# A change to a kernel

A Trainium2 kernel in raw Bass. Each change is traced through the code before it is run; then its result is given, and at the end why.

## The inputs

From the reference program:

~~~python
kernel_name = 'mk_gnn_resnorm_d2_gnn_r64_2a4d6d'
~~~

The reference program's inputs, by name, type and shape:

~~~text
x: float32 [512, 512]
src: int32 [16384]
dst: int32 [16384]
edge_attr_8: float32 [16384, 8]
edge_type_2: int32 [16384]
L0_gnn_Wq: float32 [512, 512]
L0_gnn_bq: float32 [512]
L0_gnn_Wk: float32 [512, 512]
L0_gnn_bk: float32 [512]
L0_gnn_Wv: float32 [512, 512]
L0_gnn_bv: float32 [512]
L0_gnn_Wo: float32 [512, 512]
L0_gnn_bo: float32 [512]
L0_gnn_ln1_g: float32 [512]
L0_gnn_ln1_b: float32 [512]
L0_gnn_ln2_g: float32 [512]
L0_gnn_ln2_b: float32 [512]
L0_gnn_W1: float32 [512, 1024]
L0_gnn_b1: float32 [1024]
L0_gnn_W2: float32 [1024, 512]
L0_gnn_b2: float32 [512]
L1_gnn_basis1: float32 [30, 512, 512]
L1_gnn_att1: float32 [2, 30]
L1_gnn_gate_w1: float32 [2, 512, 1]
L1_gnn_root1: float32 [512, 512]
L1_gnn_bias1: float32 [512]
L1_gnn_basis2: float32 [30, 512, 512]
L1_gnn_att2: float32 [2, 30]
L1_gnn_gate_w2: float32 [2, 512, 1]
L1_gnn_root2: float32 [512, 512]
L1_gnn_bias2: float32 [512]
~~~

## The kernel

This version passes the check below. Parts that the changes do not touch are left out, as marked.

~~~python
from contextlib import ExitStack
import concourse.bass as bass
from concourse import mybir
F32, BF16, F16 = mybir.dt.float32, mybir.dt.bfloat16, mybir.dt.float16
I32, U32 = mybir.dt.int32, mybir.dt.uint32
ALU = mybir.AluOpType
ACT = mybir.ActivationFunctionType
AX = mybir.AxisListType.X
RMAX = bass.bass_isa.ReduceOp.max
P = 128
N = 512
C = 512
NC = C // P
H = 8
D = C // H
HID = 1024
NH = HID // P
EDGES = 16384
EC = EDGES // P
TYPES = 2
BASES = 30
EPS = 1e-5
QKV_BANKS = (0, 1, 2, 3, 6, 7)
SCALE = 1.0 / 8.0
BIN = 16
NBIN = N // BIN
GROUP = 2 * P
NS = 192
PAIRS = NS // 2
FIELDS = 15
FIRST_SLOTS = 16
FIRST = 24
SLOT_TURN, TILED = 16, 32
NM = H + TYPES
UW = 3 * H + TYPES
HI_W, LO_W = NM * BIN, H * BIN
RHS_W = UW * BIN
GROUPS = 4
BP = GROUPS * BASES
TILE_ROWS = 4
TILES = C // GROUPS // TILE_ROWS
RING = 4
NO_EDGE = 2.0 ** 100
TINY = 1e-37
STEPS = H * NC
EXP_LAG, VALUE_LAG = 5, 7
ADDED0, MM0, TILE0, EV0 = 4, 4, RING, 2
COLS = ["L0_gnn_ln1_g", "L0_gnn_ln1_b", "L0_gnn_bq", "L0_gnn_bk", "L0_gnn_ln2_g", "L0_gnn_ln2_b", "L0_gnn_b1"]
ROWS = ["L0_gnn_bv", "L0_gnn_bo", "L0_gnn_b2", "L1_gnn_bias1", "L1_gnn_bias2"]
def span(start, end, step):
    return start, end - step + 1, step
def build(nc, x, src, dst, etype, attr, cols, rows, wq, wk, wv, wo, w1, w2, basis, att, gates, roots, out):
    edge_rows = nc.dram_tensor("edge_rows", (NS * P, FIELDS), F32).ap()
    w_rows = nc.dram_tensor("w_rows", (2, TYPES * GROUPS, P, C), F32).ap()
    ctx = ExitStack()
    with ctx:
        def sb(name, shape, dt=F32):
            return ctx.enter_context(nc.sbuf_tensor(name, shape, dt))
        def sem(name):
            return ctx.enter_context(nc.semaphore(name))
# ... lines 61 to 63 left out
        q_t = qk[:, 0:H * N].rearrange("p (h n) -> p h n", h=H)
        k_t, heads_t = (qk[:, a * N:(a + NC) * N].rearrange("p (c n) -> p c n", c=NC) for a in (H, H + NC))
        v1 = sb("v1", [P, NC, H // 2, 3, D])
        x0 = sb("x0", [P, NC, C])
# ... lines 68 to 92 left out
        ps = ctx.enter_context(nc.psum_tensor("ps", [P, 8, 512], F32))
        def carve(base, start, shape, dt=F32):
            n = 1
            for s in shape:
                n *= s
            size = n * (2 if dt in (BF16, F16) else 4) // 4
            v = base[:, start:start + size]
            v = v if dt == F32 else v.bitcast(dt)
            if len(shape) == 2:
                v = v.rearrange("p (a b) -> p a b", a=shape[0])
            elif len(shape) == 3:
                v = v.rearrange("p (a b c) -> p a b c", a=shape[0], b=shape[1])
            return v, start + size
# ... lines 106 to 140 left out
        edges_b = edges.rearrange("p s f -> p (s f)").bitcast(BF16).rearrange("p (s f) -> p s f", s=NS + 2)
        targets, at = carve(pool_mem, at, [4, N], BF16)
        rhs, at = carve(pool_mem, at, [4, RHS_W], BF16)
        in_bin, at = carve(pool_mem, at, [NS, BIN], BF16)
# ... lines 145 to 147 left out
        inv_sum, at = carve(pool_mem, at, [N])
        none_t, none = probs, ring[:, 3, :].rearrange("p (c n) -> p c n", c=NC)
        row4 = wrows[:, :, :, :].rearrange("p a b n -> p (a b) n")
        wo_sb = ring[:, 0, :].rearrange("p (c n) -> p c n", c=NC)
        w1_sb = ring[:, 1:3, :].rearrange("p a n -> p (a n)").rearrange("p (c n) -> p c n", c=NC)
        w2_sb, root_a, w_a = mats[:, :, 0:2], mats[:, :, 2], mats[:, :, 3:5]
# ... lines 154 to 157 left out
        gate_rows, at = carve(pool_mem, at, [2 * TYPES, C])
        y, y_t, g1_out, g1_t = z2, z2_t, x1, heads_t
        assert at <= 7200
        src_in, edges_in, attr_in, x_in, small_in = sem("src_in"), sem("edges_in"), sem("attr_in"), sem("x_in"), sem("small_in")
# ... lines 162 to 169 left out
        pmax_ready, top_ready, weight_ready = sem("pmax_ready"), sem("top_ready"), sem("weight_ready")
        bins_read, bq_ready = sem("bins_read"), sem("bq_ready")
        cnt_ready, cnt_mm, idx_ready, fields_ready = sem("cnt_ready"), sem("cnt_mm"), sem("idx_ready"), sem("fields_ready")
        src_lo_ready, dve_fields = sem("src_lo_ready"), sem("dve_fields")
        staged, stage_go = sem("staged"), sem("stage_go")
        scattered = [sem(f"scattered{i}") for i in range(2)]
        sorted_in = sem("sorted_in")
        var_ready, std_ready = sem("var_ready"), sem("std_ready")
        z_ready, z_mm, z_ev = sem("z_ready"), sem("z_mm"), sem("z_ev")
        qk_mm, qk_ev, v_mm, v_ev = sem("qk_mm"), sem("qk_ev"), sem("v_mm"), sem("v_ev")
        in_bin_ready = sem("in_bin_ready")
        target_ready = sem("target_ready")
        rhs_ready, slot_mm, slot_added = sem("rhs_ready"), sem("slot_mm"), sem("slot_added")
        none_ready, none_mm, none_ev = sem("none_ready"), sem("none_mm"), sem("none_ev")
        score_mm, max_ready, exp_done = sem("score_mm"), sem("max_ready"), sem("exp_done")
        exp_mm, prob_done, value_mm, head_done = (sem(n) for n in (
            "exp_mm", "prob_done", "value_mm", "head_done"))
        late_in, wo_in, w1_in, w2_in = sem("late_in"), sem("wo_in"), sem("w1_in"), sem("w2_in")
        wa_in, wb_in = sem("wa_in"), sem("wb_in")
        x1_mm, gates_in = sem("x1_mm"), sem("gates_in")
        z2_ready, z2_mm, z2_ev = sem("z2_ready"), sem("z2_mm"), sem("z2_ev")
        h1_mm, h1_ev, x2_mm = sem("h1_mm"), sem("h1_ev"), sem("x2_mm")
        y_ready, y_mm, y_ev = sem("y_ready"), sem("y_mm"), sem("y_ev")
        gate_ready, gate_ev = sem("gate_ready"), sem("gate_ev")
        msg_mm, msg_ev, agg_mm = sem("msg_mm"), sem("msg_ev"), sem("agg_mm")
        g1_ready, g1_mm, g1_ev = sem("g1_ready"), sem("g1_mm"), sem("g1_ev")
        out_ready, out_done = sem("out_ready"), sem("out_done")
        n_consts, early_consts = 11, 6
        def edge_fields(eng, e, done, base, last):
            hi, types, mid, lo = (fields_b[:, e, 4 + a:4 + b] for a, b in (
                (0, H), (H, H + TYPES), (H + TYPES, 2 * H + TYPES), (2 * H + TYPES, UW)))
            eng.tensor_copy(fields[:, e, 0:1].rearrange("p e f -> p (e f)"), dst_i[:, e]).then_inc(done, 1)
            eng.tensor_copy(fields[:, e, 1:2].rearrange("p e f -> p (e f)"), src_lo[:, e]).then_inc(done, 1)
            first, second = (types[:, :, t:t + 1].rearrange("p e f -> p (e f)") for t in range(TYPES))
            eng.tensor_scalar(first, typ_i[:, e], 0.0, None, ALU.is_equal).then_inc(done, 1)
            eng.tensor_tensor(mid, weight_f[:, e], hi, ALU.subtract).then_inc(done, 1)
            eng.wait_ge(done, base + 4)
            eng.tensor_scalar(second, first, -1.0, 1.0, ALU.mult, ALU.add).then_inc(done, 1)
            eng.tensor_tensor(weight_f[:, e], weight_f[:, e], hi, ALU.subtract).then_inc(done, 1)
            eng.wait_ge(done, base + 6)
            eng.tensor_tensor(lo, weight_f[:, e], mid, ALU.subtract).then_inc(last, 1)
        block = ctx.enter_context(nc.Block())
        @block.sync
        def _(sp):
            sp.dma_start(src_i, src).then_inc(src_in, 16)
            sp.dma_start(attr_sb, attr).then_inc(attr_in, 16)
            sp.dma_start(dst_i, dst).then_inc(edges_in, 16)
            sp.dma_start(typ_i, etype).then_inc(edges_in, 16)
            for layer in range(2):
                rows_of = basis[layer].rearrange("b (g i) o -> (b g) (i o)", g=GROUPS)
                to = w_rows[layer].rearrange("g (m j) o -> g m j o", j=TILE_ROWS)
                def load_tiles(m):
                    for k in range(RING):
                        sp.wait_ge(basis_mm, m + (layer * TILES + k + 1))
                        sp.dma_start(ring[0:BP, k, :], rows_of[:, bass.ds((m + k) * (TILE_ROWS * C), TILE_ROWS * C)])\
                          .then_inc(basis_in[k], 16)
                def store_rows(m):
                    for half in range(2):
                        sp.wait_ge(basis_ev, m + (layer * TILES + 2 * half + 2 + EV0))
                        for j in range(TILE_ROWS):
                            sp.dma_start(to[:, bass.ds(m + 2 * half, 2), j, :],
                                         wrows[32 * j:32 * j + TYPES * GROUPS, half, :, :]).then_inc(w_out[half], 16)
                load_tiles(0)
                with sp.Fori(*span(RING, TILES, RING)) as m:
                    load_tiles(m)
                    store_rows(m - RING)
                store_rows(TILES - RING)
            sp.wait_ge(basis_mm, 2 * TILES + TILE0)
            sp.dma_start(wo_sb, wo.rearrange("(c p) n -> p c n", p=P)).then_inc(wo_in, 16)
            sp.dma_start(w1_sb, w1.rearrange("(c p) n -> p c n", p=P)).then_inc(w1_in, 16)
            for i in range(2):
                sp.wait_ge(w_out[i], 16 * 4 * (TILES // 2))
            sp.dma_start(row4, rows[1:5, :].unsqueeze(0).to_broadcast([P, 4, C])).then_inc(late_in, 16)
            sp.wait_ge(prob_done, 2 * NC)
            for c in range(NC):
                sp.dma_start(w2_sb[:, c], w2[2 * P * c:2 * P * (c + 1), :].rearrange("(k p) n -> p k n", p=P)).then_inc(w2_in, 16)
            for layer, (w_to, root_to, w_done) in enumerate(((w_a, root_a, wa_in), (w_b, root_b, wb_in))):
                sp.wait_ge(prob_done, (5, 8)[layer] * NC)
                for c in range(NC):
                    sp.dma_start(w_to[:, c], w_rows[layer].rearrange("(t c) p n -> p c t n", t=TYPES)[:, c]).then_inc(w_done, 16)
                sp.dma_start(root_to, roots[layer].rearrange("(c p) n -> p c n", p=P)).then_inc(w_done, 16)
            sp.wait_ge(head_done, H)
            sp.dma_start(gate_rows, gates.unsqueeze(0).to_broadcast([P, 2 * TYPES, C])).then_inc(gates_in, 16)
            for c in range(NC):
                sp.wait_ge(out_ready, c + 1)
                sp.dma_start(out[c * P:(c + 1) * P, :], g1_out[:, c, :]).then_inc(out_done, 16)
            sp.wait_ge(out_done, 16 * NC)
        @block.gpsimd
        def _(pool):
            pool.iota(iota_bin[:, :], [[1, NBIN]], base=0, channel_multiplier=0,
                      allow_small_or_imprecise_dtypes=True).then_inc(bin_const, 1)
            pool.memset(ones[:, :], 1.0).then_inc(consts, 1)
            pool.memset(ident[:, :], 0.0).then_inc(consts, 1)
            pool.iota(group_diff[:, :, :], [[0, TYPES], [-1, GROUPS]], base=0, channel_multiplier=1).then_inc(consts, 1)
# ... lines 264 to 277 left out
            pool.wait_ge(pool_done, 1)
            pool.tensor_scalar(bias_top, bias_top, -1.0, None, ALU.mult).then_inc(top_ready, 1)
            pool.wait_ge(edges_in, 32)
            pool.wait_ge(src_lo_ready, 1)
# ... lines 282 to 294 left out
            def scatter(j, half, turn, n):
                if turn is not None:
                    pool.wait_ge(scattered[half], turn)
                pool.tensor_copy(stage_idx[:, half, :], edge_idx[:, bass.ds(j, 8)]).then_inc(staged, 1)
                pool.tensor_copy(stage_row[:, half, :, :], fields[:, bass.ds(j, 8), :]).then_inc(staged, 1)
                pool.wait_ge(staged, n)
                pool.sem_inc(stage_go, 1)
                for k in range(8):
                    pool.indirect_dma_start(
                        out=edge_rows, out_offset=bass.IndirectOffsetOnAxis(ap=stage_idx[:, half, k:k + 1], axis=0),
                        in_=stage_row[:, half, k, :], in_offset=None).then_inc(scattered[half], 16)
            for half in range(2):
                scatter(8 * half, half, None, 2 * half + 2)
            scatter(16, 0, 8 * 16, 6)
            pool.wait_ge(idx_ready, 2)
            pool.wait_ge(fields_ready, 1)
            scatter(24, 1, 8 * 16, 8)
            with pool.Fori(*span(32, EC, 16)) as j:
                for half in range(2):
                    scatter(j + 8 * half, half, j * 8, j // 4 + (2 * half + 2))
            for i in range(2):
                pool.wait_ge(scattered[i], EC // 2 * 16)
            pool.dma_start(edges[:, 0:NS, :], edge_rows.rearrange("(p s) f -> p s f", s=NS)).then_inc(sorted_in, 16)
            def rhs_slots(start, end):
                with pool.Fori(*span(start, end, 4)) as s:
                    for k in range(4):
                        pool.wait_ge(slot_mm, s + (k + 1))
                        factors = edges_b[:, bass.ds(s + k, 1), 4:4 + UW].rearrange("p s a -> p (s a)")
                        pool.tensor_tensor(
                            rhs[:, k, :].rearrange("p (a r) -> p a r", r=BIN), factors.unsqueeze(2).to_broadcast([P, UW, BIN]),
                            in_bin[:, bass.ds(s + k, 1), :].to_broadcast([P, UW, BIN]), ALU.mult).then_inc(rhs_ready, 1)
            pool.wait_ge(in_bin_ready, 1)
            rhs_slots(0, FIRST_SLOTS)
            pool.wait_ge(in_bin_ready, 2)
            rhs_slots(FIRST_SLOTS, NS)
        @block.scalar
        def _(act):
            act.dma_start(att_sb[:, :, :], att).then_inc(small_in, 16)
            act.dma_start(colv[:, :], cols).then_inc(small_in, 16)
            act.dma_start(x0[:, :, :], x.rearrange("(c p) n -> p c n", p=P)).then_inc(x_in, 16)
            act.dma_start(bv_row, rows[0:1, :].to_broadcast([P, C])).then_inc(small_in, 16)
            for i, w in enumerate((wq, wk, wv)):
                act.dma_start(wqkv[:, i], w.rearrange("(c p) n -> p c n", p=P)).then_inc(wqkv_in, 16)
            act.sem_inc(basis_ev, EV0)
            def roots_of_variance(n):
                for c in range(NC):
                    act.wait_ge(var_ready, NC * n + c + 1)
                    act.activation(rstd[:, c:c + 1], rstd[:, c:c + 1], ACT.Sqrt).then_inc(std_ready, 1)
            def basis_rows(half, n, turn):
                if turn is not None:
                    act.wait_ge(w_out[half], turn)
                for k in range(2):
                    act.wait_ge(basis_mm, n + (k + 1 + TILE0))
                    act.activation(wrows[:, half, k, :], ps[:, 4 + k, :], ACT.Copy).then_inc(basis_ev, 1)
            act.wait_ge(attr_in, 16)
            act.wait_ge(top_ready, 1)
# ... lines 351 to 353 left out
            act.wait_ge(weight_ready, H)
            act.activation(fields_b[:, :, 4:4 + H], weight_f, ACT.Copy).then_inc(weight_ready, 1)
            for half in range(2):
                basis_rows(half, 2 * half, None)
            roots_of_variance(0)
            act.wait_ge(small_in, 48)
# ... lines 360 to 365 left out
            for g in range(3 * NC):
                kind, m = divmod(g, NC)
                bank = QKV_BANKS[g % len(QKV_BANKS)]
                if kind < 2:
                    act.wait_ge(qk_mm, g + 1)
                if kind == 0:
                    for e in range(2):
                        own = slice(D * e, D * e + D)
                        act.activation(q_t[own, 2 * m + e, :], ps[own, bank, :], ACT.Identity, scale=-SCALE,
                                       bias=bq_scaled[own, m:m + 1]).then_inc(qk_ev, 1)
                elif kind == 1:
                    act.activation(k_t[:, m, :], ps[:, bank, :], ACT.Identity, bias=colv[:, 12 + m:13 + m]).then_inc(qk_ev, 1)
                n = RING + 2 * g
                basis_rows(g % 2, n, 64 * (n // RING))
            with act.Fori(*span(TILES - RING, 2 * TILES, 4)) as m:
                for half in range(2):
                    basis_rows(half, m + 2 * half, m * 16)
            for c in range(NC):
                act.wait_ge(none_mm, NC)
                act.activation(none[:, c, :], ps[:, c, :], ACT.Copy).then_inc(none_ev, 1)
            for k in range(STEPS):
                h, r = divmod(k, NC)
                act.wait_ge(max_ready, k + 1)
                if h >= 2:
                    act.wait_ge(exp_mm, NC * (h - 1))
                act.activation(exps[:, h % 2, r, :], ps[:, r, :], ACT.Exp, scale=-1.0,
                               bias=neg_max[:, h, r:r + 1]).then_inc(exp_done, 1)
            roots_of_variance(1)
            act.wait_ge(z2_mm, NC)
            for c in range(NC):
                act.activation(z2_t[:, c, :], ps[:, c, :], ACT.Identity, scale=colv[:, 16 + c:17 + c],
                               bias=colv[:, 20 + c:21 + c]).then_inc(z2_ev, 1)
            for m in range(NH):
                act.wait_ge(h1_mm, m + 1)
                act.activation(h1_t[:, m, :], ps[:, 4 + m % 4, :], ACT.Silu, bias=colv[:, 24 + m:25 + m]).then_inc(h1_ev, 1)
            roots_of_variance(2)
            for layer in range(2):
                to, done, ev = ((y_t, y_mm, y_ev), (g1_t, g1_mm, g1_ev))[layer]
                act.wait_ge(done, NC)
                for c in range(NC):
                    act.activation(to[:, c, :], ps[:, 4 + c, :], ACT.Copy).then_inc(ev, 1)
                act.wait_ge(gate_ready, layer + 1)
                act.activation(gate[:, :, :], gate_dot[:, :, :], ACT.Sigmoid).then_inc(gate_ev, 1)
                act.wait_ge(gate_ev, layer + 1)
                for g in range(TYPES * NC):
                    t, c = divmod(g, NC)
                    act.wait_ge(msg_mm, TYPES * NC * layer + g + 1)
                    act.activation(msgs[:, t, c, :], ps[:, 4 + c, :], ACT.Copy,
                                   scale=gate[:, c, t:t + 1]).then_inc(msg_ev, 1)
            roots_of_variance(3)
        @block.vector
        def _(dve):
            count = [0]
            def step(ins):
                count[0] += 1
                ins.then_inc(dve_done, 1)
                dve.wait_ge(dve_done, count[0])
# ... lines 423 to 435 left out
            dve.wait_ge(attr_in, 16)
            dve.tensor_reduce(bias_max[:, :], attr_sb.rearrange("p e h -> p h e"), AX, ALU.max).then_inc(pmax_ready, 1)
            dve.wait_ge(cnt_mm, 1)
            step(dve.tensor_scalar(bin_pairs_i[:, :], ps[:, 7, NBIN:2 * NBIN], float(GROUP - 1), None, ALU.add))
# ... lines 440 to 445 left out
            def edge_places(e, n):
                here = places[:, :, 0:n]
                step(dve.tensor_tensor(here, running[:, :, e], bin_off.unsqueeze(2).to_broadcast([P, NBIN, n]), ALU.add))
                step(dve.tensor_tensor(here, here, onehot_bin[:, :, e], ALU.mult))
                step(dve.tensor_reduce(pos[:, e], here.rearrange("p b e -> p e b"), AX, ALU.add))
                step(dve.tensor_copy(pos_i[:, e], pos[:, e]))
                step(dve.tensor_scalar(pos_lo[:, e], pos_i[:, e], P - 1, None, ALU.bitwise_and))
                step(dve.tensor_scalar(pos_hi[:, e], pos_i[:, e], 7, None, ALU.logical_shift_right))
                dve.scalar_tensor_tensor(edge_idx[:, e], pos_lo[:, e], float(NS), pos_hi[:, e],
                                         ALU.mult, ALU.add).then_inc(idx_ready, 1)
            dve.tensor_scalar(src_lo, src_i, BIN - 1, None, ALU.bitwise_and).then_inc(src_lo_ready, 1)
            edge_places(slice(0, FIRST), FIRST)
            def norm(n, v, to, ready, arrive):
                def finish(c):
                    dve.wait_ge(std_ready, NC * n + c + 1)
                    step(dve.reciprocal(rstd[:, c:c + 1], rstd[:, c:c + 1]))
                    dve.tensor_scalar(to[:, c, :], v[:, c, :], mv[:, c, 0:1], rstd[:, c:c + 1], ALU.subtract, ALU.mult)\
                       .then_inc(ready, 1)
                for c in range(NC):
                    arrive(c)
                    step(dve.bn_stats(stats[:, c, :], v[:, c, :]))
                    step(dve.bn_aggr(mv[:, c, :], stats[:, c, :]))
                    dve.tensor_scalar(rstd[:, c:c + 1], mv[:, c, 1:2], EPS, None, ALU.add).then_inc(var_ready, 1)
                    if c >= 1:
                        finish(c - 1)
# ... lines 471 to 475 left out
            for layer in range(2):
                dve.tensor_tensor(
                    att_blk[0:BP, layer, 0:TYPES * GROUPS].rearrange("p (t g) -> p t g", t=TYPES), group_mask[0:BP, :, :],
                    att_sb[:, layer, :].unsqueeze(2).to_broadcast([BP, TYPES, GROUPS]), ALU.mult).then_inc(att_ready, 1)
            dve.tensor_scalar(bq_scaled[:, :], colv[:, 8:12], -SCALE, None, ALU.mult).then_inc(bq_ready, 1)
            dve.wait_ge(x_in, 16)
            norm(0, x0, z, z_ready, lambda c: None)
# ... lines 483 to 485 left out
            dve.wait_ge(weight_ready, H + 1)
            edge_fields(dve, slice(FIRST, EC), dve_fields, 0, fields_ready)
            dve.wait_ge(consts, n_consts)
            cmp = dense[0:1, 0:PAIRS * NBIN].rearrange("p (s b) -> p s b", b=NBIN)
            dve.wait_ge(idx_ready, 2)
            step(dve.tensor_tensor(cmp, bin_base[0:1, 0:NBIN].unsqueeze(1).to_broadcast([1, PAIRS, NBIN]),
                                   iota_pair[:, :].unsqueeze(2).to_broadcast([1, PAIRS, NBIN]), ALU.is_le))
            pair_f = dense[0:1, PAIRS * NBIN:PAIRS * NBIN + PAIRS]
            step(dve.tensor_reduce(pair_f, cmp, AX, ALU.add))
            step(dve.tensor_scalar(pair_off[:, :], pair_f, -1.0, float(BIN), ALU.add, ALU.mult))
            for c in range(NC):
                dve.wait_ge(v_mm, c + 1)
# ... lines 498 to 502 left out
            step(dve.memset(edges[:, NS:NS + 2, :], 0.0))
            for start, end in ((0, FIRST_SLOTS), (FIRST_SLOTS, NS)):
                n = end - start
                dve.tensor_tensor(in_bin[:, start:end, :], edges[:, start:end, 1:2].to_broadcast([P, n, BIN]),
                                  iota_src[:, :].unsqueeze(1).to_broadcast([P, n, BIN]), ALU.is_equal).then_inc(in_bin_ready, 1)
            def target(s, k):
                dve.tensor_scalar(targets[:, k, :], iota_node[:, :], edges[:, bass.ds(s, 1), 0:1].rearrange("p s f -> p (s f)"),
                                  None, ALU.is_equal).then_inc(target_ready, 1)
            dve.sem_inc(slot_added, ADDED0)
            target(0, 0)
            target(1, 1)
            with dve.Fori(*span(0, NS, 8)) as s:
                for k in range(0, 8, 2):
                    target(s + (k + 2), (k + 2) % 4)
                    target(s + (k + 3), (k + 3) % 4)
                    offset = dve.value_load(pair_off[0:1, bass.ds(s // 2 + k // 2, 1)], min_val=0, max_val=N - BIN)
                    dve.wait_ge(slot_mm, s + (k + 2 + MM0))
                    dve.wait_ge(slot_added, s + (k + ADDED0))
                    to = mats.rearrange("p c a r -> p (c a) r")[:, :, bass.ds(offset, BIN)]\
                        .rearrange("p (b a) r -> p b a r", b=2)
                    bank = k % 4
                    got = ps[:, bank:bank + 2, 0:2 * HI_W].rearrange("p b (a r) -> p b a r", r=BIN)
                    dve.tensor_tensor(to, got, to, ALU.add).then_inc(slot_added, 2)
            dve.wait_ge(slot_added, NS + ADDED0)
            for c in range(NC):
                step(dve.tensor_tensor(none_t[:, c, :], mats[:, c, H, :], mats[:, c, H + 1, :], ALU.add))
                dve.tensor_scalar(none_t[:, c, :], none_t[:, c, :], 0.0, NO_EDGE, ALU.is_equal, ALU.mult).then_inc(none_ready, 1)
            def largest(k):
                h, r = divmod(k, NC)
                dve.wait_ge(score_mm, k + 1)
                dve.tensor_tensor_reduce(out=ps[:, r, :], in0=ps[:, r, :], in1=none[:, r, :], scale=1.0, scalar=NO_EDGE,
                                         op0=ALU.add, op1=ALU.min, accum_out=neg_max[:, h, r:r + 1]).then_inc(max_ready, 1)
            def prob(k):
                h, c = divmod(k, NC)
                dve.wait_ge(exp_mm, k + 1)
                if h >= 1:
                    dve.wait_ge(value_mm, k + 1 - NC)
                dve.tensor_tensor(probs[:, c, :], ps[:, 4 + k % 2, :], mats[:, c, h, :], ALU.mult).then_inc(prob_done, 1)
            def head_out(h):
                halves = [(slice(D * e, D * e + D), slice(D * (1 - e), D * (1 - e) + D)) for e in range(2)]
                for e, (mine, others) in enumerate(halves):
                    dve.wait_ge(value_mm, NC * (h + e + 1))
                    step(dve.tensor_scalar(inv_sum[mine], ps[others, 6 + e, :], TINY, None, ALU.max))
                step(dve.reciprocal(inv_sum, inv_sum))
                for e, (mine, others) in enumerate(halves):
                    dve.tensor_tensor(heads_t[mine, h // 2, :], ps[mine, 6 + e, :], inv_sum[mine],
                                      ALU.mult).then_inc(head_done, 1)
                dve.wait_ge(head_done, h + 2)
            dve.wait_ge(none_ev, NC)
            for k in range(STEPS + VALUE_LAG + 1):
                if k < STEPS:
                    largest(k)
                if 0 <= k - EXP_LAG < STEPS:
                    prob(k - EXP_LAG)
                if k - VALUE_LAG > 0 and (k - VALUE_LAG) % (2 * NC) == 0:
                    head_out((k - VALUE_LAG) // NC - 2)
                if k == STEPS:
                    dve.wait_ge(late_in, 16)
                if STEPS <= k < STEPS + NC:
                    step(dve.tensor_tensor(x0[:, k - STEPS, :], x0[:, k - STEPS, :], row4[:, 0, :], ALU.add))
            def bring_x1(c):
                dve.wait_ge(x1_mm, c + 1)
                step(dve.tensor_tensor(x1[:, c, :], ps[:, 4 + c, :], x0[:, c, :], ALU.add))
            norm(1, x1, z2, z2_ready, bring_x1)
            for c in range(NC):
                step(dve.tensor_tensor(x0[:, c, :], x0[:, c, :], row4[:, 0, :], ALU.subtract))
                step(dve.tensor_tensor(x0[:, c, :], x0[:, c, :], x1[:, c, :], ALU.add))
                step(dve.tensor_tensor(x0[:, c, :], x0[:, c, :], row4[:, 1, :], ALU.add))
            def bring_x2(c):
                dve.wait_ge(x2_mm, c + 1)
                step(dve.tensor_tensor(x0[:, c, :], ps[:, c, :], x0[:, c, :], ALU.add))
            norm(2, x0, y, y_ready, bring_x2)
            def gate_dots(layer, v, c):
                for t in range(TYPES):
                    ins = dve.tensor_tensor_reduce(out=junk[:, t, :], in0=v[:, c, :], in1=gate_rows[:, TYPES * layer + t, :],
                                                   scale=1.0, scalar=0.0, op0=ALU.mult, op1=ALU.add,
                                                   accum_out=gate_dot[:, c, t:t + 1])
                    if (c, t) == (NC - 1, TYPES - 1):
                        ins.then_inc(gate_ready, 1)
                    else:
                        step(ins)
            dve.wait_ge(gates_in, 16)
# ... lines 585 to 587 left out
            for c in range(NC):
                dve.wait_ge(agg_mm, c + 1)
                step(dve.tensor_tensor(g1_out[:, c, :], ps[:, c, :], row4[:, 2, :], ALU.add))
                dve.tensor_scalar(g1_out[:, c, :], g1_out[:, c, :], 0.0, None, ALU.max).then_inc(g1_ready, 1)
                dve.wait_ge(g1_ready, c + 1)
                if c == 0:
# ... lines 594 to 597 left out
            def bring_out(c):
                dve.wait_ge(agg_mm, NC + c + 1)
                step(dve.tensor_tensor(x0[:, c, :], ps[:, c, :], y[:, c, :], ALU.add))
            norm(3, x0, g1_out, out_ready, bring_out)
        @block.tensor
        def _(pe):
            mm = nc.tensor.matmul
            def transpose_rows(v, r, bank, ready, done):
                pe.wait_ge(ready, r + 1)
                for c in range(NC):
                    last = nc.tensor.transpose(ps[:, bank + c, r * P:(r + 1) * P], v[:, r, c * P:(c + 1) * P], ident[:, :])
                last.then_inc(done, 1)
            def product(bank, pairs, done=None, start=True, stop=True):
                for i, (l, r) in enumerate(pairs):
                    last = mm(ps[:, bank, :], l, r, start=start and i == 0, stop=stop and i == len(pairs) - 1)
                if done is not None:
                    last.then_inc(done, 1)
            def then_transposes(make, v, bank, ready, done):
                for n in range(NC):
                    make(n)
                    if n >= 1:
                        transpose_rows(v, n - 1, bank, ready, done)
                transpose_rows(v, NC - 1, bank, ready, done)
            def basis_tile(layer, k, n, turn):
                pe.wait_ge(basis_in[k], turn)
                pe.wait_ge(basis_ev, n + 1)
                for j in range(TILE_ROWS):
                    last = mm(ps[32 * j:32 * j + 32, 4 + k % 2, :], att_blk[0:BP, layer, :],
                              ring[0:BP, k, j * C:(j + 1) * C], start=True, stop=True)
                last.then_inc(basis_mm, 1)
# ... lines 628 to 641 left out
            for g in range(3 * NC):
                kind, m = divmod(g, NC)
                bank = QKV_BANKS[g % len(QKV_BANKS)]
                if g >= len(QKV_BANKS):
                    f = g - len(QKV_BANKS)
                    pe.wait_ge(qk_ev, 2 * (f + 1) if f < NC else NC + f + 1)
                own = slice(m * P, (m + 1) * P)
                if kind < 2:
                    product(bank, [(wqkv[:, kind, c, own], z_t[:, c, :]) for c in range(NC)], qk_mm)
                else:
                    product(bank, [(z_t[:, c, own], wqkv[:, 2, c, :]) for c in range(NC)], v_mm)
                for n in range(RING + 2 * g, RING + 2 * g + 2):
                    basis_tile(0, n % RING, n, 16 * (n // RING + 1))
            for n in range(TILES - RING, TILES):
                basis_tile(0, n % RING, n, 16 * (n // RING + 1))
            with pe.Fori(*span(TILES, 2 * TILES - TILED // RING, RING)) as m:
                for k in range(RING):
                    basis_tile(1, k, m + k, m * (16 // RING) + 16)
            pe.wait_ge(qk_ev, 3 * NC)
            pe.wait_ge(v_ev, NC)
            def slot(s, k):
                pe.wait_ge(target_ready, s + (k + 1))
                pe.wait_ge(rhs_ready, s + (k + 1))
                if k % 2 == 0:
                    pe.wait_ge(slot_added, s + (k + 2))
                for c in range(NC):
                    bank = k // 2 % 2 * 2 + c // 2
                    o = ps[:, bank, HI_W * (c % 2):HI_W * (c % 2) + HI_W]
                    t = targets[:, k % 4, c * P:(c + 1) * P]
                    mm(o, t, rhs[:, k % 4, 0:HI_W], start=k % 2 == 0 and c % 2 == 0, stop=False)
                    mm(o[:, 0:LO_W], t, rhs[:, k % 4, HI_W:HI_W + LO_W], start=False, stop=False)
                    last = mm(o[:, 0:LO_W], t, rhs[:, k % 4, HI_W + LO_W:RHS_W], start=False,
                              stop=k % 2 == 1 and c % 2 == 1)
                last.then_inc(slot_mm, 1)
            with pe.Fori(*span(0, TILED, SLOT_TURN)) as s:
                for k in range(SLOT_TURN):
                    slot(s, k)
                    if k % 4 == 3:
                        t = k // 4
                        first = 2 * TILES - TILED // RING
                        basis_tile(1, t, s // (SLOT_TURN // RING) + (first + t), s + (first * 16 // RING + 16))
            with pe.Fori(*span(TILED, NS, 8)) as s:
                for k in range(8):
                    slot(s, k)
            pe.wait_ge(slot_added, NS + ADDED0)
            for r in range(NC):
                transpose_rows(none_t, r, 0, none_ready, none_mm)
            pe.wait_ge(basis_ev, 2 * TILES + EV0)
            def scores(k):
                h, r = divmod(k, NC)
                if h == 0:
                    pe.wait_ge(none_ev, r + 1)
                else:
                    pe.wait_ge(exp_done, k + 1 - NC)
                mm(ps[:, r, :], q_t[:, h, r * P:(r + 1) * P], k_t[:, h // 2, :], start=True, stop=True).then_inc(score_mm, 1)
            def transpose_exps(k):
                h, c = divmod(k, NC)
                pe.wait_ge(exp_done, NC * (h + 1))
                if k >= 2:
                    pe.wait_ge(prob_done, k - 1)
                for r in range(NC):
                    last = nc.tensor.transpose(ps[:, 4 + k % 2, r * P:(r + 1) * P], exps[:, h % 2, r, c * P:(c + 1) * P],
                                               ident[:, :])
                last.then_inc(exp_mm, 1)
            def values(k):
                h, c = divmod(k, NC)
                pe.wait_ge(prob_done, k + 1)
                if h >= 2 and c == 0:
                    pe.wait_ge(head_done, h - 1)
                mm(ps[:, 6 + h % 2, :], v1[:, c, h // 2, h % 2:h % 2 + 2, :].rearrange("p a d -> p (a d)"), probs[:, c, :],
                   start=c == 0, stop=c == NC - 1).then_inc(value_mm, 1)
            for k in range(STEPS + VALUE_LAG):
                if k < STEPS:
                    scores(k)
                if 0 <= k - EXP_LAG < STEPS:
                    transpose_exps(k - EXP_LAG)
                if k >= VALUE_LAG:
                    values(k - VALUE_LAG)
            pe.wait_ge(wo_in, 16)
            pe.wait_ge(head_done, H)
            then_transposes(lambda n: product(4 + n, [(heads_t[:, c, n * P:(n + 1) * P], wo_sb[:, c, :])
                                                      for c in range(NC)], x1_mm),
                            z2, 0, z2_ready, z2_mm)
            pe.wait_ge(w1_in, 16)
            for m in range(NH):
                if m == 0:
                    pe.wait_ge(z2_ev, NC)
                if m >= 4:
                    pe.wait_ge(h1_ev, m - 3)
                product(4 + m % 4, [(w1_sb[:, c, m * P:(m + 1) * P], z2_t[:, c, :]) for c in range(NC)], h1_mm)
            pe.wait_ge(w2_in, 16 * NC)
            pe.wait_ge(h1_ev, NH)
            then_transposes(lambda n: product(n, [(h1_t[:, m, n * P:(n + 1) * P], w2_sb[:, m // 2, m % 2, :])
                                                  for m in range(NH)], x2_mm),
                            y, 4, y_ready, y_mm)
            for layer in range(2):
# ... lines 738 to 741 left out
                for n in range(NC):
                    product(n, [(in_t[:, c, n * P:(n + 1) * P], root[:, c, :]) for c in range(NC)], stop=False)
                for g in range(TYPES * NC):
                    t, n = divmod(g, NC)
                    if g >= 4:
                        pe.wait_ge(msg_ev, TYPES * NC * layer + g - 3)
                    product(4 + n, [(in_t[:, c, n * P:(n + 1) * P], w[:, c, t, :]) for c in range(NC)], msg_mm)
                pe.wait_ge(msg_ev, TYPES * NC * (layer + 1))
                def aggregate(n):
                    product(n, [(mats[:, c, H + t, n * P:(n + 1) * P], msgs[:, t, c, :]) for t in range(TYPES)
                                for c in range(NC)], agg_mm, start=False)
                if layer == 0:
                    then_transposes(aggregate, g1_out, 4, g1_ready, g1_mm)
# ... lines 755 to 757 left out
def kernel(**inputs):
# ... lines 759 to 761 left out
    def a(name):
        return np.ascontiguousarray(np.asarray(inputs[name]))
    def column(v):
        return v.reshape(-1, P).T
# ... lines 766 to 779 left out
    t = {k: nc.dram_tensor(k, v.shape, mybir.dt.from_np(v.dtype), kind="ExternalInput").ap() for k, v in arrays.items()}
    out = nc.dram_tensor("out", (N, C), F32, kind="ExternalOutput").ap()
# ... lines 782 to 786 left out
~~~

## The check

Each version is built for the chip and then run in the instruction-level simulator with its race detector on. The run must end, and the outputs must be finite and agree with the reference within bounds. A version can fail by a data race, a semaphore race, a deadlock, NaN or inf, wrong values, a read of memory that it has not written, or a refusal by the build. The simulator fills memory that was never written with NaN and refuses most reads of bytes that still belong to an earlier tile. The race detector takes semaphore waits and drains, with what follows from them, as order. Queue order serves between TensorE's matmuls and transposes, except in the row-tile case below; on another engine it does not order a compute instruction's write after an earlier compute instruction's read, whatever the distance. It also counts as data races, when nothing orders them, two engines on one PSUM bank and 32-partition quadrant, reads included; two matmuls from different row tiles of one tiling mode into one bank and quadrant; and two Pool instructions in which different Q7 cores both read or both write the same 16 partitions, the cores being counted from each operand's start partition. A wait on an engine's compute instruction covers its earlier compute instructions. Most reads of SBUF or PSUM bytes last written under another tensor's name are refused, padding included.

## Change 1, to the kernel above

~~~diff
--- before.py
+++ after.py
@@ -30,7 +30,7 @@
 FIELDS = 15
 FIRST_SLOTS = 16
 FIRST = 24
-SLOT_TURN, TILED = 16, 32
+SLOT_TURN, TILED = 16, 80
 NM = H + TYPES
 UW = 3 * H + TYPES
 HI_W, LO_W = NM * BIN, H * BIN
@@ -44,6 +44,7 @@
 TINY = 1e-37
 STEPS = H * NC
 EXP_LAG, VALUE_LAG = 5, 7
+INVERT_LAG = VALUE_LAG + 2 * NC + 1
 ADDED0, MM0, TILE0, EV0 = 4, 4, RING, 2
 COLS = ["L0_gnn_ln1_g", "L0_gnn_ln1_b", "L0_gnn_bq", "L0_gnn_bk", "L0_gnn_ln2_g", "L0_gnn_ln2_b", "L0_gnn_b1"]
 ROWS = ["L0_gnn_bv", "L0_gnn_bo", "L0_gnn_b2", "L1_gnn_bias1", "L1_gnn_bias2"]
@@ -179,11 +180,11 @@
         qk_mm, qk_ev, v_mm, v_ev = sem("qk_mm"), sem("qk_ev"), sem("v_mm"), sem("v_ev")
         in_bin_ready = sem("in_bin_ready")
         target_ready = sem("target_ready")
-        rhs_ready, slot_mm, slot_added = sem("rhs_ready"), sem("slot_mm"), sem("slot_added")
+        rhs_ready, last_rhs_ready, slot_mm, slot_added = sem("rhs_ready"), sem("last_rhs_ready"), sem("slot_mm"), sem("slot_added")
         none_ready, none_mm, none_ev = sem("none_ready"), sem("none_mm"), sem("none_ev")
         score_mm, max_ready, exp_done = sem("score_mm"), sem("max_ready"), sem("exp_done")
-        exp_mm, prob_done, value_mm, head_done = (sem(n) for n in (
-            "exp_mm", "prob_done", "value_mm", "head_done"))
+        exp_mm, prob_done, value_mm = sem("exp_mm"), sem("prob_done"), sem("value_mm")
+        head_sums, sums_kept, inverted, head_done = sem("head_sums"), sem("sums_kept"), sem("inverted"), sem("head_done")
         late_in, wo_in, w1_in, w2_in = sem("late_in"), sem("wo_in"), sem("w1_in"), sem("w2_in")
         wa_in, wb_in = sem("wa_in"), sem("wb_in")
         x1_mm, gates_in = sem("x1_mm"), sem("gates_in")
@@ -195,6 +196,11 @@
         g1_ready, g1_mm, g1_ev = sem("g1_ready"), sem("g1_mm"), sem("g1_ev")
         out_ready, out_done = sem("out_ready"), sem("out_done")
         n_consts, early_consts = 11, 6
+        def slot_rhs(eng, s, k):
+            factors = edges_b[:, bass.ds(s + k, 1), 4:4 + UW].rearrange("p s a -> p (s a)")
+            return eng.tensor_tensor(
+                rhs[:, k % 4, :].rearrange("p (a r) -> p a r", r=BIN), factors.unsqueeze(2).to_broadcast([P, UW, BIN]),
+                in_bin[:, bass.ds(s + k, 1), :].to_broadcast([P, UW, BIN]), ALU.mult)
         def edge_fields(eng, e, done, base, last):
             hi, types, mid, lo = (fields_b[:, e, 4 + a:4 + b] for a, b in (
                 (0, H), (H, H + TYPES), (H + TYPES, 2 * H + TYPES), (2 * H + TYPES, UW)))
@@ -248,7 +254,7 @@
                 for c in range(NC):
                     sp.dma_start(w_to[:, c], w_rows[layer].rearrange("(t c) p n -> p c t n", t=TYPES)[:, c]).then_inc(w_done, 16)
                 sp.dma_start(root_to, roots[layer].rearrange("(c p) n -> p c n", p=P)).then_inc(w_done, 16)
-            sp.wait_ge(head_done, H)
+            sp.wait_ge(head_done, H // 2)
             sp.dma_start(gate_rows, gates.unsqueeze(0).to_broadcast([P, 2 * TYPES, C])).then_inc(gates_in, 16)
             for c in range(NC):
                 sp.wait_ge(out_ready, c + 1)
@@ -316,17 +322,20 @@
                 pool.wait_ge(scattered[i], EC // 2 * 16)
             pool.dma_start(edges[:, 0:NS, :], edge_rows.rearrange("(p s) f -> p s f", s=NS)).then_inc(sorted_in, 16)
             def rhs_slots(start, end):
-                with pool.Fori(*span(start, end, 4)) as s:
-                    for k in range(4):
+                with pool.Fori(*span(start, end, 8)) as s:
+                    for k in range(7):
                         pool.wait_ge(slot_mm, s + (k + 1))
-                        factors = edges_b[:, bass.ds(s + k, 1), 4:4 + UW].rearrange("p s a -> p (s a)")
-                        pool.tensor_tensor(
-                            rhs[:, k, :].rearrange("p (a r) -> p a r", r=BIN), factors.unsqueeze(2).to_broadcast([P, UW, BIN]),
-                            in_bin[:, bass.ds(s + k, 1), :].to_broadcast([P, UW, BIN]), ALU.mult).then_inc(rhs_ready, 1)
+                        slot_rhs(pool, s, k).then_inc(rhs_ready, 1)
+                    pool.sem_inc(rhs_ready, 1)
             pool.wait_ge(in_bin_ready, 1)
             rhs_slots(0, FIRST_SLOTS)
             pool.wait_ge(in_bin_ready, 2)
             rhs_slots(FIRST_SLOTS, NS)
+            for pair in range(H // 2):
+                pool.wait_ge(head_sums, 4 * (pair + 1))
+                pool.tensor_scalar(inv_sum, inv_sum, TINY, None, ALU.max).then_inc(sums_kept, 1)
+                pool.wait_ge(inverted, pair + 1)
+                pool.tensor_tensor(heads_t[:, pair, :], heads_t[:, pair, :], inv_sum, ALU.mult).then_inc(head_done, 1)
         @block.scalar
         def _(act):
             act.dma_start(att_sb[:, :, :], att).then_inc(small_in, 16)
@@ -383,6 +392,14 @@
             for c in range(NC):
                 act.wait_ge(none_mm, NC)
                 act.activation(none[:, c, :], ps[:, c, :], ACT.Copy).then_inc(none_ev, 1)
+            def head_copy(h):
+                e = h % 2
+                mine, others = slice(D * e, D * e + D), slice(D * (1 - e), D * (1 - e) + D)
+                act.wait_ge(value_mm, NC * (h + 1))
+                act.activation(heads_t[mine, h // 2, :], ps[mine, 6 + e, :], ACT.Copy).then_inc(head_sums, 1)
+                if h >= 2:
+                    act.wait_ge(head_done, h // 2)
+                act.activation(inv_sum[mine], ps[others, 6 + e, :], ACT.Copy).then_inc(head_sums, 1)
             for k in range(STEPS):
                 h, r = divmod(k, NC)
                 act.wait_ge(max_ready, k + 1)
@@ -390,6 +407,10 @@
                     act.wait_ge(exp_mm, NC * (h - 1))
                 act.activation(exps[:, h % 2, r, :], ps[:, r, :], ACT.Exp, scale=-1.0,
                                bias=neg_max[:, h, r:r + 1]).then_inc(exp_done, 1)
+                if k > VALUE_LAG and (k - VALUE_LAG) % NC == 0:
+                    head_copy((k - VALUE_LAG) // NC - 1)
+            for h in range((STEPS - 1 - VALUE_LAG) // NC, H):
+                head_copy(h)
             roots_of_variance(1)
             act.wait_ge(z2_mm, NC)
             for c in range(NC):
@@ -513,6 +534,8 @@
             target(1, 1)
             with dve.Fori(*span(0, NS, 8)) as s:
                 for k in range(0, 8, 2):
+                    if k == 6:
+                        slot_rhs(dve, s, 7).then_inc(last_rhs_ready, 1)
                     target(s + (k + 2), (k + 2) % 4)
                     target(s + (k + 3), (k + 3) % 4)
                     offset = dve.value_load(pair_off[0:1, bass.ds(s // 2 + k // 2, 1)], min_val=0, max_val=N - BIN)
@@ -538,24 +561,21 @@
                 if h >= 1:
                     dve.wait_ge(value_mm, k + 1 - NC)
                 dve.tensor_tensor(probs[:, c, :], ps[:, 4 + k % 2, :], mats[:, c, h, :], ALU.mult).then_inc(prob_done, 1)
-            def head_out(h):
-                halves = [(slice(D * e, D * e + D), slice(D * (1 - e), D * (1 - e) + D)) for e in range(2)]
-                for e, (mine, others) in enumerate(halves):
-                    dve.wait_ge(value_mm, NC * (h + e + 1))
-                    step(dve.tensor_scalar(inv_sum[mine], ps[others, 6 + e, :], TINY, None, ALU.max))
-                step(dve.reciprocal(inv_sum, inv_sum))
-                for e, (mine, others) in enumerate(halves):
-                    dve.tensor_tensor(heads_t[mine, h // 2, :], ps[mine, 6 + e, :], inv_sum[mine],
-                                      ALU.mult).then_inc(head_done, 1)
-                dve.wait_ge(head_done, h + 2)
+            def invert(pair, part):
+                dve.wait_ge(sums_kept, pair + 1)
+                own = inv_sum[:, part * P:(part + 1) * P]
+                step(dve.reciprocal(own, own))
+                if part == NC - 1:
+                    dve.sem_inc(inverted, 1)
             dve.wait_ge(none_ev, NC)
-            for k in range(STEPS + VALUE_LAG + 1):
+            for k in range(STEPS + VALUE_LAG + 3):
                 if k < STEPS:
                     largest(k)
                 if 0 <= k - EXP_LAG < STEPS:
                     prob(k - EXP_LAG)
-                if k - VALUE_LAG > 0 and (k - VALUE_LAG) % (2 * NC) == 0:
-                    head_out((k - VALUE_LAG) // NC - 2)
+                pair, part = divmod(k - INVERT_LAG, 2 * NC)
+                if pair >= 0 and part < NC:
+                    invert(pair, part)
                 if k == STEPS:
                     dve.wait_ge(late_in, 16)
                 if STEPS <= k < STEPS + NC:
@@ -661,7 +681,10 @@
             pe.wait_ge(v_ev, NC)
             def slot(s, k):
                 pe.wait_ge(target_ready, s + (k + 1))
-                pe.wait_ge(rhs_ready, s + (k + 1))
+                if k % 8 == 7:
+                    pe.wait_ge(last_rhs_ready, s // 8 + (k // 8 + 1))
+                else:
+                    pe.wait_ge(rhs_ready, s + (k + 1))
                 if k % 2 == 0:
                     pe.wait_ge(slot_added, s + (k + 2))
                 for c in range(NC):
@@ -707,7 +730,7 @@
                 h, c = divmod(k, NC)
                 pe.wait_ge(prob_done, k + 1)
                 if h >= 2 and c == 0:
-                    pe.wait_ge(head_done, h - 1)
+                    pe.wait_ge(head_sums, 2 * (h - 1))
                 mm(ps[:, 6 + h % 2, :], v1[:, c, h // 2, h % 2:h % 2 + 2, :].rearrange("p a d -> p (a d)"), probs[:, c, :],
                    start=c == 0, stop=c == NC - 1).then_inc(value_mm, 1)
             for k in range(STEPS + VALUE_LAG):
@@ -718,9 +741,13 @@
                 if k >= VALUE_LAG:
                     values(k - VALUE_LAG)
             pe.wait_ge(wo_in, 16)
-            pe.wait_ge(head_done, H)
-            then_transposes(lambda n: product(4 + n, [(heads_t[:, c, n * P:(n + 1) * P], wo_sb[:, c, :])
-                                                      for c in range(NC)], x1_mm),
+            pe.wait_ge(head_done, H // 2 - 1)
+            pe.wait_ge(head_sums, 2 * H)
+            for n in range(NC):
+                product(4 + n, [(heads_t[:, c, n * P:(n + 1) * P], wo_sb[:, c, :]) for c in range(NC - 1)], stop=False)
+            pe.wait_ge(head_done, H // 2)
+            then_transposes(lambda n: product(4 + n, [(heads_t[:, NC - 1, n * P:(n + 1) * P], wo_sb[:, NC - 1, :])],
+                                              x1_mm, start=False),
                             z2, 0, z2_ready, z2_mm)
             pe.wait_ge(w1_in, 16)
             for m in range(NH):
~~~

### Trace

1. The hunks in order.
 - `TILED` goes 16,32 to 16,80: more basis tiles run inside the slot loop (PE banks 4 and 5, `ring`, `basis_mm`).
 - `INVERT_LAG = VALUE_LAG + 2 * NC + 1` is new.
 - New semaphores: `last_rhs_ready`, `head_sums`, `sums_kept`, `inverted`.
 - `slot_rhs` is a shared helper that writes `rhs[:, k % 4]`.
 - SP waits `head_done` for `H // 2` before `gate_rows`.
 - Pool builds 7 of each 8 slots and does a bare `sem_inc(rhs_ready, 1)`. Then it runs four rounds over `inv_sum` and `heads_t`.
 - ACT gains `head_copy`, which moves PSUM banks 6 and 7 to `heads_t` and `inv_sum`.
 - DVE builds slot 7 of each 8. `head_out` becomes `invert(pair, part)`, and the loop bound becomes `STEPS + VALUE_LAG + 3`.
 - PE waits `last_rhs_ready` for slot 7, `head_sums` before reusing banks 6 and 7, and splits the wo product.

2. `TILED`. `TILES` = 512/4/4 = 32, so `first` = 64 - 20 = 44. The preceding PE loop covers tiles 32..43 in trips 32, 36, 40. The slot loop runs s = 0, 16, 32, 48, 64, four tiles each, which is 44..63. At s = 0, t = 0 the turn is 44*16/4+16 = 192 = 16*12, the twelfth load of ring slot 0. At s = 64, t = 3 the tile is 16+44+3 = 63 and the turn is 256 = 16*16. The rest is slots 80..191 in 14 trips of 8. The counts agree. Banks 4 and 5 stay apart from slot banks 0..3.

3. DVE's slot 7: may it overwrite `rhs[:, 3]` while PE still reads slot s+3? The k = 4 turn ended with `wait_ge(slot_mm, s + 10)`. With the base `MM0` = 4 this means slots through s+5 have finished, so s+3 is done. Pool's next write there is slot s+11, behind `slot_mm` >= s+12, which means slot s+7 is done. PE ran that slot only after `last_rhs_ready`. The buffer is safe in both directions.

4. Does DVE read its own `in_bin` unfenced? For s = 0 the wait on slot 5 goes through PE's `rhs_ready` wait to a Pool product made after `in_bin_ready` 1. For s = 16 the same chain goes through `in_bin_ready` 2. s = 8 reads slot 15, in the first part. The chain orders it. `last_rhs_ready` is awaited at s//8 + k//8 + 1: 1 for s = 0, k = 7; 4 for s = 16, k = 15; 24 for the last slot, against 24 DVE increments.

5. Pool's `sem_inc(rhs_ready, 1)` has no wait on slot 6's product before it. The Trainium skill's PSUM page says that sequencer-only instructions wait only for dispatch of earlier ones, not completion. PE's wait for slot 6 is `rhs_ready` >= s+7. If slots 0..5 have counted and the bare increment fires early, that wait could be met before slot 6 is written. Whether this `sem_inc` is a sequencer-only operation is not shown by the printed lines. This stays a possible fault, dependent on timing and on how the increment is modelled.

6. ACT's `head_copy` order. It is called at k = 11, 15, 19, 23, 27, 31 for h = 0..5; `range((31 - 7) // 4, 8)` adds h = 6, 7. All eight heads are copied, giving 16 `head_sums`. For h = 0, mine is partitions 0..63 and the sums come from 64..127 of bank 6. The second copy reads the opposite half, as the removed DVE lines did. PE's head h waits 2*(h-1), the two copies of every head through h-2, before bank 6 + h%2 is rewritten. ACT may access PSUM, and Pool touches only SBUF here. `inv_sum` reuse for h = 2 waits `head_done` 1, after Pool's product of pair 0.

7. Does the cycle ACT to Pool to DVE to ACT progress for pair 0? `invert(0, 0..3)` falls at DVE k = 16..19. `sums_kept` 1 needs four `head_sums`, from ACT k = 11 and 15. The second needs `value_mm` 8, from `values(7)` in PE turn 14, which depends on probabilities through 7, done by DVE k = 12. ACT at k = 19 then waits `head_done` 1, which needs DVE's part 3 at k = 19, behind `largest(19)` and `prob(14)`. `prob(14)` needs `exp_mm` 15 from PE turn 19, whose `exp_done` >= 16 is already met by ACT's exp 15. No cycle. Pair 1 falls at k = 24..27 and pair 2 at k = 32..35, in the same pattern.

8. Does DVE reach the last pair? The loop is `for k in range(STEPS + VALUE_LAG + 3)`. `STEPS` = 8*4 = 32 and `VALUE_LAG` = 7, so k runs 0..41. `INVERT_LAG` = 7 + 8 + 1 = 16. `divmod(k - 16, 8)` gives pair 3, part 0 at k = 40; pair 3, part 1 at k = 41; parts 2 and 3 would need k = 42 and 43. Neither turn exists.

9. The consequence: `if part == NC - 1: dve.sem_inc(inverted, 1)` fires at k = 19, 27 and 35 only, so `inverted` ends at 3. Pool's loop has four rounds, and round `pair` = 3 does `pool.wait_ge(inverted, pair + 1)`, which is >= 4. No other printed line increments `inverted`; the unchanged left-out lines cannot hold the name, which the change creates. Pool stops there, and `head_done` stays at 3.

10. Downstream: PE passes `head_done` 3 and `head_sums` 16, issues the first three parts of the wo product, then stops at `pe.wait_ge(head_done, H // 2)`, which is 4. `x1_mm` never rises, so DVE's `bring_x1(0)` waits for ever, ACT waits for `var_ready`, and SP waits at `head_done` 4. Every engine is stuck. Schedule plays no part.

11. The wo split otherwise holds: banks 4..7 are opened by `start` in the first part, with three contraction chunks, and closed with `start=False` in the second. The groups lie in separate banks.

12. Forecast. The bare `rhs_ready` increment of step 5 is earlier in time but only possible. The missing two turns of the DVE loop are certain on every schedule: `inverted` stops at 3 against a wait for 4. The run is expected to hang after the third head pair.

Verdict before the run: it deadlocks (chance of passing: 3 in 100).

### Result

The version failed with a semaphore race.

~~~text
SemaphoreRace: Pool (I-718) increments semaphore 148:rhs_ready from 7 to 8 and is not ordered after PE (I-2428)'s wait for it >= 4, which can be met by Pool (I-641) (incremented it to 4) and also by this update: on hardware the wait may pass after either.
~~~

## Trying a fix

Step 5: Pool's bare increment (I-718, 7 to 8) is ordered neither after PE's wait (I-2428, >= 4) nor after I-641's counted increment. Slot 6's product must carry both counts. Steps 8 to 10 hold too: `inverted` stops at 3, so the DVE loop needs 44 turns.

~~~diff
--- before.py
+++ after.py
@@ -326,6 +326,5 @@
                     for k in range(7):
                         pool.wait_ge(slot_mm, s + (k + 1))
-                        slot_rhs(pool, s, k).then_inc(rhs_ready, 1)
-                    pool.sem_inc(rhs_ready, 1)
+                        slot_rhs(pool, s, k).then_inc(rhs_ready, 2 if k == 6 else 1)
             pool.wait_ge(in_bin_ready, 1)
             rhs_slots(0, FIRST_SLOTS)
@@ -569,5 +568,5 @@
                     dve.sem_inc(inverted, 1)
             dve.wait_ge(none_ev, NC)
-            for k in range(STEPS + VALUE_LAG + 3):
+            for k in range(STEPS + VALUE_LAG + 5):
                 if k < STEPS:
                     largest(k)
~~~

Every `rhs_ready` increment now comes from a completed Pool product, after the earlier products' increments. Slot 6 moves the count from s+6 to s+8, and slot s+8 still waits for s+9. The DVE loop reaches k = 43, so `inverted` reaches 4 and `head_done` 4. The two extra turns run only `invert`. The remaining risk is a race in the head copies or in left-out aliasing that the first message hid; the traced waits make that less likely. Chance of passing: 85 in 100.

The patched version passed the check.

The run confirms that the two edits together pass; the patched version was not run on a chip. The patch cures the race: the eighth count now comes with product 6's completion, and the change's split of slots between Pool and DVE stays, with no wait added. The try's "must carry both counts" is too strong: a Pool wait for the seven products' counts before the bare increment would order it as well. The longer DVE loop was never tested alone, so the run does not show that the old bound hangs; that rests on the count of turns.

## Why change 1 failed

The rule is from the PSUM skill page: a sequencer-only instruction waits only for the dispatch of earlier engine instructions. Pool's last `slot_mm` wait, at 7 with `MM0` = 4, covers slots 0 to 2, so the loose count can stand in for product 3's; the waits for 5, 6 and 7 are exposed alike. Before the change each count sat on its own product. By that rule a chip could read `rhs[:, 3]` unfinished. Not run there.

The trace in hindsight. Step 12 chose the hang, although step 5 had found the faulty line. Step 5 left it "possible" because the nature of `sem_inc` was "not shown", although the page it cites counts semaphore operations among the sequencer-only instructions, and step 12 ranked it below the hang. The check counts a missing order whatever the timing, and this wait comes long before the heads. Of the other bare increments shown, `act.sem_inc(basis_ev, EV0)` and `dve.sem_inc(slot_added, ADDED0)` only set a starting count, and the two that report earlier engine work are fenced: `pool.wait_ge(staged, n)` before `pool.sem_inc(stage_go, 1)`, and `step(dve.reciprocal(own, own))`, which waits on `dve_done`, before `dve.sem_inc(inverted, 1)`.

Step 5 also named only slot 6's wait, while slot 3's is exposed first.

Steps 8 to 10 follow from the printed code, but that hang was not run, the race coming first. The patched version lacks it: `STEPS + VALUE_LAG + 5` is 44, so k reaches 43, where pair 3 has its last part.

To carry over. When a change adds a bare `sem_inc` after engine instructions that increment the same semaphore, check, for each wait that the loose count could help to meet, that the increment is ordered after that wait or after the increments that the wait counts. A wait on the completion of those instructions gives the second order. Then work out the lowest wait for which neither order holds. Rank such a missing order as certain for a race detector where the loose count can stand in for one that the wait counts, and ahead of a hang that comes later in the program.
